# Ternary weight quantisation in half-width slices interleaved with the next pass's normalisation, and the first value-matrix split moved into the score phase

A Trainium2 kernel in raw Bass, reviewed for correctness before it was run.

## The reference

~~~python
import numpy as np
import jax
import jax.numpy as jnp
def _softmax(x, axis=-1):
    return jax.nn.softmax(x, axis=axis)
def _gelu(x):
    return jax.nn.gelu(x, approximate=True)
def _silu(x):
    return jax.nn.silu(x)
def _sigmoid(x):
    return jax.nn.sigmoid(x)
def _layernorm(x, axis=-1, eps=1e-05):
    m = jnp.mean(x, axis=axis, keepdims=True)
    v = jnp.var(x, axis=axis, keepdims=True)
    return (x - m) / jnp.sqrt(v + eps)
def _scatter_add(tgt, idx, src, axis=0):
    return tgt.at[idx].add(src)
def _segment_sum(src, seg, n):
    return jax.ops.segment_sum(src, seg, n)
kernel_name = 'mk_decoder_preln_d1_seqx_r4_f5f559'
def setup_inputs(seed: int=0):
    np.random.seed(seed)
    _w = jnp.asarray
    def _rec_inputs():
        import jax
        import jax.numpy as jnp
        _rk = jax.random.key(seed)
        x = 7.22e-05 + 1 * jax.random.normal(jax.random.fold_in(_rk, 1), (4, 512, 512), jnp.float32)
        _lenS = 512 - jax.random.randint(jax.random.fold_in(_rk, 7), (4,), 0, max(1, 512 // 4) + 1, jnp.int32)
        _lenS2 = 512 - jax.random.randint(jax.random.fold_in(_rk, 8), (4,), 0, max(1, 512 // 4) + 1, jnp.int32)
        _ctx_2048P = jax.random.normal(jax.random.fold_in(_rk, 11), (4, 16, 512), jnp.float32)
        _ctx_2048c = jax.random.dirichlet(jax.random.fold_in(_rk, 511), 0.3 * jnp.ones((16,), jnp.float32), (4, 512))
        _ctx_2048t = jnp.einsum('bsk,bkd->bsd', _ctx_2048c, _ctx_2048P)
        _ctx_2048t = _ctx_2048t * jax.lax.rsqrt(jnp.mean(jnp.square(_ctx_2048t)) + 1e-12) * 0.953939
        ctx_2048 = 4.13588e-05 + 0.999923 * (_ctx_2048t + 0.3 * jax.random.normal(jax.random.fold_in(_rk, 611), (4, 512, 512), jnp.float32))
        return (x, ctx_2048)
    x, ctx_2048 = _rec_inputs()
    def _L0_attn_setup():
        import jax, jax.numpy as jnp
        import numpy as np
        import math
        N_Q = 128
        N_K = 128
        N_V = 128
        D_MODEL = 512
        N_HEADS = 16
        B, T = (8, 1024)
        key = jax.random.key(seed)
        ks = jax.random.split(key, 9)
        s = 0.02
        return {'x': jax.random.normal(ks[0], (B, T, D_MODEL), dtype=jnp.float32), 'Wq': jax.random.normal(ks[1], (D_MODEL, N_Q * N_HEADS), dtype=jnp.float32) * s, 'bq': jnp.zeros((N_Q * N_HEADS,), dtype=jnp.float32), 'Wk': jax.random.normal(ks[2], (D_MODEL, N_K * N_HEADS), dtype=jnp.float32) * s, 'bk': jnp.zeros((N_K * N_HEADS,), dtype=jnp.float32), 'Wv': jax.random.normal(ks[3], (D_MODEL, N_V * N_HEADS), dtype=jnp.float32) * s, 'bv': jnp.zeros((N_V * N_HEADS,), dtype=jnp.float32), 'Wo': jax.random.normal(ks[4], (N_V * N_HEADS, D_MODEL), dtype=jnp.float32) * s, 'bo': jnp.zeros((D_MODEL,), dtype=jnp.float32)}
    _L0_attn_all = _L0_attn_setup()
    _L0_attn_in = {k: v for k, v in _L0_attn_all.items() if k in ('Wq', 'bq', 'Wk', 'bk', 'Wv', 'bv', 'Wo', 'bo')}
    del _L0_attn_all
    def _L0_xattn_setup():
        import jax, jax.numpy as jnp
        import numpy as np
        N_HEAD = 8
        key = jax.random.key(seed)
        k1, k2, k3 = jax.random.split(key, 3)
        B, D, L = (4, 256, 512)
        q = jax.random.normal(k1, (B, D, L), dtype=jnp.float32)
        k = jax.random.normal(k2, (B, D, L), dtype=jnp.float32)
        v = jax.random.normal(k3, (B, D, L), dtype=jnp.float32)
        gamma = jnp.ones((), dtype=jnp.float32)
        return {'q': q, 'k': k, 'v': v, 'gamma': gamma}
    _L0_xattn_all = _L0_xattn_setup()
    _L0_xattn_in = {k: v for k, v in _L0_xattn_all.items() if k in ('gamma',)}
    del _L0_xattn_all
    def _L0_ffn_setup():
        import jax, jax.numpy as jnp
        import numpy as np
        D_MODEL = 512
        HIDDEN = int(2 * D_MODEL * 4 / 3)
        def ternary_quant(w):
            s = jnp.mean(jnp.abs(w))
            q = jnp.clip(jnp.round(w / s), -1.0, 1.0) * s
            return w + jax.lax.stop_gradient(q - w)
        key = jax.random.key(seed)
        k0, k1, k2, k3 = jax.random.split(key, 4)
        x = jax.random.normal(k0, (4, 1024, D_MODEL), dtype=jnp.float32)
        std_in = 1.0 / np.sqrt(D_MODEL)
        std_h = 1.0 / np.sqrt(HIDDEN)
        w1 = jax.random.uniform(k1, (HIDDEN, D_MODEL), jnp.float32, -std_in, std_in)
        w3 = jax.random.uniform(k2, (HIDDEN, D_MODEL), jnp.float32, -std_in, std_in)
        w2 = jax.random.uniform(k3, (D_MODEL, HIDDEN), jnp.float32, -std_h, std_h)
        return {'x': x, 'w1': w1, 'w3': w3, 'w2': w2}
    _L0_ffn_all = _L0_ffn_setup()
    _L0_ffn_in = {k: v for k, v in _L0_ffn_all.items() if k in ('w1', 'w3', 'w2')}
    del _L0_ffn_all
    return {'x': x, 'ctx_2048': ctx_2048, 'L0_attn_Wq': _L0_attn_in['Wq'], 'L0_attn_bq': _L0_attn_in['bq'], 'L0_attn_Wk': _L0_attn_in['Wk'], 'L0_attn_bk': _L0_attn_in['bk'], 'L0_attn_Wv': _L0_attn_in['Wv'], 'L0_attn_bv': _L0_attn_in['bv'], 'L0_attn_Wo': _L0_attn_in['Wo'], 'L0_attn_bo': _L0_attn_in['bo'], 'L0_xattn_gamma': _L0_xattn_in['gamma'], 'L0_ffn_w1': _L0_ffn_in['w1'], 'L0_ffn_w3': _L0_ffn_in['w3'], 'L0_ffn_w2': _L0_ffn_in['w2']}
def reference(x, ctx_2048, L0_attn_Wq, L0_attn_bq, L0_attn_Wk, L0_attn_bk, L0_attn_Wv, L0_attn_bv, L0_attn_Wo, L0_attn_bo, L0_xattn_gamma, L0_ffn_w1, L0_ffn_w3, L0_ffn_w2):
    import jax
    import jax.numpy as jnp
    def _L0_attn_ref(x, Wq, bq, Wk, bk, Wv, bv, Wo, bo):
        import jax, jax.numpy as jnp
        import numpy as np
        import math
        N_Q = 128
        N_K = 128
        N_V = 128
        D_MODEL = 512
        N_HEADS = 16
        B, T = (8, 1024)
        Bx, Tx, _ = x.shape
        q = (x @ Wq + bq).reshape(Bx, Tx, N_Q, N_HEADS)
        k = (x @ Wk + bk).reshape(Bx, Tx, N_K, N_HEADS)
        v = (x @ Wv + bv).reshape(Bx, Tx, N_V, N_HEADS)
        q = jnp.transpose(q, (0, 3, 2, 1))
        k = jnp.transpose(k, (0, 3, 1, 2))
        v = jnp.transpose(v, (0, 3, 2, 1))
        att = jax.nn.softmax(q @ k / math.sqrt(N_K), axis=-1)
        y = att @ v
        y = jnp.transpose(y, (0, 2, 1, 3)).reshape(Bx, -1, N_V * N_HEADS)
        return y @ Wo + bo
    def _L0_xattn_ref(q, k, v, gamma):
        import jax, jax.numpy as jnp
        import numpy as np
        N_HEAD = 8
        B, Dq, Lq = q.shape
        Dv, Lk = (v.shape[-2], v.shape[-1])
        h = N_HEAD
        dq = Dq // h
        dv = Dv // h
        qh = q.reshape(B, h, dq, Lq)
        kh = k.reshape(B, h, dq, Lk)
        vh = v.reshape(B, h, dv, Lk)
        scale = 1.0 / jnp.sqrt(jnp.asarray(dq, dtype=q.dtype))
        qk = jnp.einsum('bhdq,bhdl->bhql', qh, kh) * scale
        sm = jax.nn.softmax(qk, axis=-1)
        ret = jnp.einsum('bhql,bhdl->bhdq', sm, vh)
        ret = ret.reshape(B, Dv, Lq)
        return gamma * ret
    def _L0_ffn_ref(x, w1, w3, w2):
        import jax, jax.numpy as jnp
        import numpy as np
        D_MODEL = 512
        HIDDEN = int(2 * D_MODEL * 4 / 3)
        def ternary_quant(w):
            s = jnp.mean(jnp.abs(w))
            q = jnp.clip(jnp.round(w / s), -1.0, 1.0) * s
            return w + jax.lax.stop_gradient(q - w)
        w1q = ternary_quant(w1)
        w3q = ternary_quant(w3)
        w2q = ternary_quant(w2)
        h1 = jnp.einsum('bsd,hd->bsh', x, w1q)
        h3 = jnp.einsum('bsd,hd->bsh', x, w3q)
        g = jax.nn.silu(h1) * h3
        return jnp.einsum('bsh,dh->bsd', g, w2q)
    x = x + _L0_attn_ref(_layernorm(x, axis=-1), L0_attn_Wq, L0_attn_bq, L0_attn_Wk, L0_attn_bk, L0_attn_Wv, L0_attn_bv, L0_attn_Wo, L0_attn_bo)
    x = x + _L0_xattn_ref(_layernorm(x, axis=-1), ctx_2048, ctx_2048, L0_xattn_gamma)
    x = x + _L0_ffn_ref(_layernorm(x, axis=-1), L0_ffn_w1, L0_ffn_w3, L0_ffn_w2)
    return x
_drawn_inputs = setup_inputs
def setup_inputs(seed=0):
    import zlib
    import numpy as np
    out = dict(_drawn_inputs(seed))
    spreads = {'L0_attn_bq': (0.0, 0.388),
     'L0_attn_bk': (0.0, 0.385),
     'L0_attn_bv': (0.0, 0.8),
     'L0_attn_bo': (0.0, 0.1)}
    factors = {}
    for name, (base, spread) in spreads.items():
        noise = np.random.default_rng([zlib.crc32(name.encode()), seed]).standard_normal(out[name].shape)
        drawn = base * np.exp(spread * noise) if base else spread * noise
        out[name] = jnp.asarray(drawn.astype(out[name].dtype))
    for name, factor in factors.items():
        out[name] = (out[name] * factor).astype(out[name].dtype)
    return out
~~~

## The kernel before

This version passed the check below.

Parts that the change does not touch are left out, as marked.

~~~python
from contextlib import ExitStack
import concourse.bass as bass
from concourse import mybir
F32 = mybir.dt.float32
F32R = mybir.dt.float32r
I32 = mybir.dt.int32
ACT = mybir.ActivationFunctionType
ALU = mybir.AluOpType
AX = mybir.AxisListType.X
P = 128
B, T, C = 4, 512, 512
CK = C // P
TJ = T // P
NH, HG = 16, 4
GROUPS = NH // HG
PB = 2
PASSES = B // PB
EPS = 1e-5
SCALE_A = float(P) ** -0.5
XH, XD = 8, 64
SCALE_X = float(XD) ** -0.5
HID = int(2 * C * 4 / 3)
HC = -(-HID // P)
HP = HC * P
KAPPA = 64.0
WP = 105
WS = HID * C // WP // GROUPS
assert WP * WS * GROUPS == HID * C
TANH_LAG, GATE_LAG = 1, 1
RING_A = 4
LN_PARTS = 3 + TJ
def attention_tiles():
    for i in range(PB):
        for c in range(CK):
            yield "G", 0, i, c
    for p in range(PASSES):
        for g in range(GROUPS):
            for c in range(CK):
                for i in range(PB):
                    yield "M", p, g, c, i
        for j in range(GROUPS):
            for c in range(CK):
                yield "Y", p, j, 0, c
            for c in range(CK):
# ... lines 45 to 52 left out
A = {key: n for n, key in enumerate(attention_tiles())}
# ... lines 54 to 61 left out
def three_passes(pe, out, wh, wl, xh, xl, start, stop, shared=False):
    pe.matmul(out, wh, xh, start=start, stop=False, skip_group_check=shared)
    pe.matmul(out, wh, xl, start=False, stop=False, skip_group_check=shared)
    return pe.matmul(out, wl, xh, start=False, stop=stop, skip_group_check=shared)
def decoder_block(nc, x, ctx, wk, wq, wo, wvt, bk, bq, bv_col, bo, gamma, w1t, w3t, w2t, out):
    x1_dram = nc.dram_tensor("x1_scratch", [B, T, C], F32, kind="Internal").ap()
    stat_dram = nc.dram_tensor("stat_scratch", [B, T, 2], F32, kind="Internal").ap()
    wq_dram = [nc.dram_tensor(f"ternary_scratch{w}", list(v.shape), F32, kind="Internal").ap()
               for w, v in enumerate((w1t, w3t, w2t))]
    w_flat = [v.rearrange("a b -> (a b)").rearrange("(p n) -> p n", p=WP) for v in (w1t, w3t, w2t)]
    wq_flat = [v.rearrange("a b -> (a b)").rearrange("(p n) -> p n", p=WP) for v in wq_dram]
    stack = ExitStack()
    with stack:
        def sem(name):
            return stack.enter_context(nc.semaphore(name))
        s = {}
        for name in (
            "ident", "xn_a0", "xn_b0", "xn_a1", "xn_b1", "raw_a", "raw_b", "row_in", "bv_in", "bo_in", "x_in", "wadd_a", "wadd_b",
            "link", "xn", "ph", "pl_dve", "pl_pool", "a_ready", "a_hi", "a_free",
            "wah", "wal_dve", "wal_pool", "wbh", "wbl",
            "s_done", "s_read", "mx", "nmx", "rinv", "pn", "att_ready", "att_free", "pth", "ptl",
            "out_ready", "out_free", "xbo", "x1_ready", "x1_out",
            "w_abs_in0", "w_abs_in1", "w_abs_in2", "w_raw0", "w_raw1", "w_raw2", "w_abs", "w_sum", "w_q", "w_pad", "w_low",
            "w_stored0", "w_stored1", "w_stored2",
            "x1d_in0", "x1d_in1", "kd_in0", "kd_in1", "gam_in", "w_in", "x2_in", "x2_kept", "r_half", "u0_ready", "u1_ready", "u0_free", "u1_free", "gh2", "gl2", "y_ready", "st_in", "xq", "qh", "ql", "kh", "kl", "vth",
# ... lines 87 to 91 left out
        ident = stack.enter_context(nc.sbuf_tensor("ident", [P, P], F32))
        wsum = stack.enter_context(nc.sbuf_tensor("wsum", [P, 3, GROUPS], F32))
        wmean = stack.enter_context(nc.sbuf_tensor("wmean", [P, 3], F32))
        wthr = stack.enter_context(nc.sbuf_tensor("wthr", [P, 2, 3], F32))
        wscale = stack.enter_context(nc.sbuf_tensor("wscale", [P, 1], F32))
        bst = stack.enter_context(nc.sbuf_tensor("bst", [P, TJ, 6], F32))
        mvar = stack.enter_context(nc.sbuf_tensor("mvar", [P, TJ, 2], F32))
        rstd, ntmp, nvar = (stack.enter_context(nc.sbuf_tensor(n, [P, TJ], F32)) for n in ("rstd", "ntmp", "nvar"))
        stat = stack.enter_context(nc.sbuf_tensor("stat", [P, PB, TJ, 2], F32))
        bvc = stack.enter_context(nc.sbuf_tensor("bvc", [P, NH], F32))
        dv = stack.enter_context(nc.sbuf_tensor("dv", [P, HG], F32))
        mx, nmx, rs, rinv = (stack.enter_context(nc.sbuf_tensor(n, [P, 2, 4], F32)) for n in ("mx", "nmx", "rs", "rinv"))
        bank = [stack.enter_context(nc.psum_tensor(f"bank{i}", [P, 512], F32)) for i in range(8)]
        CREDIT = {"dve": ("y", "u0_free", "u1_free"), "pool": ("gl2",), "sp": ("y_out",)}
        def credit(eng, name):
            for c in CREDIT[name]:
                eng.sem_inc(s[c], 1)
        def gate(eng, name):
            eng.sem_inc(s["gate_" + name], 1)
        mem_a = ExitStack()
        def sa(name, shape, dt=F32):
            return mem_a.enter_context(nc.sbuf_tensor(name, shape, dt))
        mem_w = ExitStack()
        wraw = mem_w.enter_context(nc.sbuf_tensor("wraw", [WP, 3, WS], F32))
        wlow = mem_w.enter_context(nc.sbuf_tensor("wlow", [WP, WS], F32))
        mem_w.close()
        gh, gl = [None] * PB, [None] * PB
        gh[0], gl[0] = sa("gh_0", [P, CK, C], F32R), sa("gl_0", [P, CK, C], F32R)
        mem_n = ExitStack()
        xnf = [mem_n.enter_context(nc.sbuf_tensor(f"xnf{i}", [P, TJ, C], F32)) for i in range(PB)]
        mem_n.close()
        gh[1], gl[1] = sa("gh_1", [P, CK, C], F32R), sa("gl_1", [P, CK, C], F32R)
        raw_a, raw_b = sa("raw_a", [P, CK, 512]), sa("raw_b", [P, CK, 512])
        ph, pl = sa("ph", [P, PB, TJ, C], F32R), sa("pl", [P, PB, TJ, C], F32R)
        wah, wal = sa("wah", [P, CK, 512], F32R), sa("wal", [P, CK, 512], F32R)
        wbh, wbl = sa("wbh", [P, CK, 512], F32R), sa("wbl", [P, CK, 512], F32R)
        ptf = sa("ptf", [P, GROUPS, 2, 512])
        pth, ptl = sa("pth", [P, 2, 512], F32R), sa("ptl", [P, 2, 512], F32R)
        mem_s = ExitStack()
        mh = mem_s.enter_context(nc.sbuf_tensor("mh", [P, 2, PB, 512], F32R))
        ml = mem_s.enter_context(nc.sbuf_tensor("ml", [P, 2, PB, 512], F32R))
        wabs = mem_s.enter_context(nc.sbuf_tensor("wabs", [WP, 3, WS], F32))
        pw = mem_s.enter_context(nc.sbuf_tensor("pw", [P, 2, 512], F32))
# ... lines 135 to 140 left out
        def a_bank(u):
            return bank[u % RING_A]
        def pair_bank(pr):
            return bank[4 + pr]
        def late_bank(n):
            return bank[6 + n % 2]
        def pair(p, g, pr):
            return (p * GROUPS + g) * 2 + pr
        def out_index(p, j, i, a):
            return ((p * GROUPS + j) * PB + i) * HG + a
        def load(p, step):
            return p * 2 * GROUPS + step
        def wal_dve(p, step):
            return 2 * GROUPS * p + 2 * min(step, GROUPS)
        def wal_pool(p, step):
            return 6 * GROUPS * p + (2 * step if step <= GROUPS else 2 * GROUPS + 4 * (step - GROUPS))
        def wadd_a(p, step):
            return CK * (GROUPS * p + step)
        def wadd_b(p, step):
            return CK * load(p, step)
        def wait_a(eng, p, step, c):
            if step < GROUPS and c < 2:
# ... lines 163 to 172 left out
        def sb(name, shape, dt=F32):
            return mem_b.enter_context(nc.sbuf_tensor(name, shape, dt))
# ... lines 175 to 197 left out
        S_TILES = 4 * XH
        T_TILES = XH + 4 * XH + TJ
        U_PIECES = 2 * HC
        LINK_B = 2 + 1 + 12
# ... lines 202 to 221 left out
        def sp_head(sp, b, h):
            slot, n = h % 2, b * XH + h
            if h >= 2 or not isinstance(b, int) or b > 0:
                sp.wait_ge(s["ql"], n - 1)
                gate(sp, "sp")
                sp.wait_ge(s["t_ready"], t_v(b, h - 2) + 1 if h >= 2 else t_v(b - 1, XH - 2 + h) + 1)
            for half in range(2):
                part = slice(XD * half, XD * (half + 1))
                sp.dma_start(x1d[part, slot, :], rows(x1_dram, b)[XD * h:XD * (h + 1), :]).then_inc(s[f"x1d_in{slot}"], 16)
                sp.dma_start(kd[part, slot, :], rows(ctx, b)[XD * h:XD * (h + 1), :]).then_inc(s[f"kd_in{slot}"], 16)
        def sp_stats(sp, b):
            if not isinstance(b, int) or b > 0:
                sp.wait_ge(s["xq"], b * XH)
            for half in range(2):
                sp.dma_start(stx[XD * half:XD * (half + 1)], rows(stat_dram, b).rearrange("(h p) c -> p h c", p=XD)).then_inc(s["st_in"], 16)
        def sp_rows(sp, b, f):
            if b is not None:
# ... lines 239 to 251 left out
        def stage_b_sp(sp):
            last = PASSES - 1
            sp.wait_ge(s["a_ready"], A["Y", last, GROUPS - 1, 1, CK - 1] + 1)
            sp.wait_ge(s["wal_pool"], wal_pool(PASSES, 0))
            sp.wait_ge(s["wbl"], CK * load(PASSES, 0))
# ... lines 257 to 270 left out
            sp.dma_start(w2[:, 0:full, :].bitcast(F32), wq_dram[2][0:full * P, :].rearrange("(c p) n -> p c n", p=P)).then_inc(s["w_in"], 16)
            sp.dma_start(w2[0:chunk_rows(full), full, :].bitcast(F32), wq_dram[2][full * P:HID, :]).then_inc(s["w_in"], 16)
            sp_rows(sp, 1, None)
            with sp.Fori(2, B) as b:
# ... lines 275 to 298 left out
        def pe_sx(pe, b, h, q):
# ... lines 300 to 305 left out
            pe.matmul(s_bank[q % 2][:], lhs, kl[:, h % 2, :], start=False, stop=True).then_inc(s["s_ready"], 1)
        def pe_ret(pe, b, h, half):
            n = b * XH + h
            pe.wait_ge(s["t_free"], t_p(b, h, 2 * half + 1) + 1)
            if half == 0:
                pe_wait(pe, "r_free", n, 1)
# ... lines 312 to 408 left out
        def act_tanh(act, f, piece):
# ... lines 410 to 412 left out
            if w == 0:
                act.wait_ge(s["u0_ready"], n + 1)
                act.wait_ge(s["u0_free"], 1 + n)
                act.activation(th[0:m, :], u_bank[0][0:m, :], ACT.Tanh, scale=wthr[0:m, 0, 0:1]).then_inc(s["tanh"], 1)
        def act_gate(act, f, piece):
            i, w = piece // 2, piece % 2
# ... lines 419 to 462 left out
        def dve_q(dve, b, h):
# ... lines 464 to 467 left out
            dve.tensor_scalar(x1d[:, slot, :], x1d[:, slot, :], stx[:, h, 0:1], stx[:, h, 1:2],
                              ALU.subtract, ALU.mult).then_inc(s["xq"], 1)
        def dve_vt(dve, b, h):
            tb = t_bank[(5 * h - 4 if h else 0) % 2][:].rearrange("p (c n) -> p c n", n=P)
            dve.wait_ge(s["vth"], b * XH + (h + 1))
            dve.tensor_tensor(vts[:, h % 4, :, XD:P], tb[:, :, XD:P], vts[:, h % 4, :, 0:XD].bitcast(F32),
                              ALU.subtract).then_inc(s["t_free"], 1)
        def dve_px(dve, b, h, q):
            tb = t_bank[t_p(0, h, q) % 2][:].rearrange("p (c n) -> p c n", n=P)
            dve.wait_ge(s["pxh"], b * S_TILES + (4 * h + q + 1))
            dve.tensor_tensor(pxl[:, :, q * P:(q + 1) * P], tb, pxh[:, :, q * P:(q + 1) * P].bitcast(F32),
                              ALU.subtract).then_inc(s["t_free"], 1)
        def dve_max(dve, b, h, q):
            dve.wait_ge(s["s_ready"], b * S_TILES + (4 * h + q + 1))
# ... lines 482 to 533 left out
        def dve_x3n(dve, b, t):
            dve.wait_ge(s["t_ready"], t_x3(b, 0))
            dve.tensor_scalar(pe_x[:, t, :], x2[:, t, :], mv_b[:, t, 0:1], rstd_b[:, t:t + 1], ALU.subtract, ALU.mult).then_inc(s["x3n"], 1)
        def dve_x3l(dve, b, t):
            tb = t_bank[t_x3(0, t) % 2][:].rearrange("p (c n) -> p c n", n=P)
            dve.wait_ge(s["x3h"], b * TJ + (t + 1))
            dve.tensor_tensor(x3l[:, :, t * P:(t + 1) * P], tb, x3h[:, :, t * P:(t + 1) * P].bitcast(F32),
                              ALU.subtract).then_inc(s["t_free"], 1)
        def dve_turn(dve, b, f, nxt, between=None):
            for n in range(S_TILES):
# ... lines 544 to 601 left out
        def pool_prep(pool, b, h):
            n, slot = b * XH + h, h % 2
            pool.wait_ge(s["kh"], n + 1)
            pool.tensor_tensor(kl[:, slot, :], kd[:, slot, :], kh[:, slot, :].bitcast(F32), ALU.subtract).then_inc(s["kl"], 1)
            pool.wait_ge(s["qh"], n + 1)
            pool.wait_ge(s["kl"], n + 1)
            pool.tensor_tensor(qst[XD:P, slot, :], x1d[XD:P, slot, :], qst[XD:P, slot, :].bitcast(F32), ALU.subtract).then_inc(s["ql"], 1)
            pool.wait_ge(s["ql"], n + 1)
        def pool_prob(pool, b, h, q):
# ... lines 611 to 613 left out
        def pool_up(pool, f, piece):
            i, w = piece // 2, piece % 2
            if w:
                m = chunk_rows(i)
                pool.wait_ge(s["gh2"], f * HC + (i + 1))
                pool.tensor_tensor(gtl[0:m, i, :], gf[0:m, :], gth[0:m, i, :].bitcast(F32), ALU.subtract).then_inc(s["gl2"], 1)
        def pool_turn(pool, b, f, nxt):
            if isinstance(b, int) and b == 0:
# ... lines 622 to 643 left out
        def halves(ap):
            v = ap.rearrange("(p j) c -> p j c", j=TJ)
            return v[:, 0:2], v[:, 2:4]
        def sp_rows_in(sp, p, i):
            one, two = halves(x[PB * p + i])
            sp.dma_start(xnf[i][:, 0:2], one).then_inc(s[f"xn_a{i}"], 16)
            sp.dma_start(xnf[i][:, 2:4], two).then_inc(s[f"xn_b{i}"], 16)
        def sp_slot_a(sp, p, step):
            wait_raw_a_free(sp, p, step)
            src = wk[step] if step < GROUPS else wo[step - GROUPS]
            sp.dma_start(raw_a[:], src.rearrange("(c p) n -> p c n", p=P)).then_inc(s["raw_a"], 16)
        def sp_slot_b(sp, p, step):
            if p or step:
                sp.wait_ge(s["wbl"], CK * load(p, step))
            src = wq[step].rearrange("(c p) n -> p c n", p=P) if step < GROUPS else wvt[step - GROUPS]
            sp.dma_start(raw_b[:], src).then_inc(s["raw_b"], 16)
        def sp_row(sp, w, b, g):
# ... lines 661 to 667 left out
            b = PB * p + i
            sp.wait_ge(s["x1_ready"], b + 1)
            sp.dma_start(x1_dram[b].rearrange("(p j) c -> p j c", j=TJ), xacc[:, i]).then_inc(s["x1_out"], 16)
            sp.dma_start(stat_dram[b].rearrange("(p j) c -> p j c", j=TJ), stat[:, i]).then_inc(s["x1_out"], 16)
        def sp_magnitudes(sp, q, w):
            if q:
                sp.wait_ge(s["w_abs"], 3 * (q - 1) + w + 1)
            sp.dma_start(wabs[:, w, :], w_flat[w][:, q * WS:(q + 1) * WS]).then_inc(s[f"w_abs_in{w}"], 16)
        def sp_ternary_in(sp, step):
            q, w = divmod(step, 3)
            if q:
                sp.wait_ge(s[f"w_stored{w}"], 16 * q)
            sp.dma_start(wraw[:, w, :], w_flat[w][:, q * WS:(q + 1) * WS]).then_inc(s[f"w_raw{w}"], 16)
        def sp_ternary_out(sp, step):
            q, w = divmod(step, 3)
            sp.wait_ge(s["w_q"], step + 1)
            sp.dma_start(wq_flat[w][:, q * WS:(q + 1) * WS], wraw[:, w, :]).then_inc(s[f"w_stored{w}"], 16)
        def sp_scores(sp, p):
            for g in range(GROUPS):
                sp_slot_a(sp, p, g + 1)
                if g + 1 < GROUPS:
                    sp.wait_ge(s["wadd_b"], wadd_b(p, g + 1))
                    sp_row(sp, wk, bk, g + 1)
                sp_slot_b(sp, p, g + 1)
                if p == 0 and g + 1 < GROUPS:
                    sp_magnitudes(sp, g + 1, 0)
                    sp_magnitudes(sp, g + 1, 1)
                if g + 1 < GROUPS:
                    sp.wait_ge(s["wadd_a"], wadd_a(p, g + 2))
                    sp_row(sp, wq, bq, g + 1)
                if p == 0 and g + 1 < GROUPS:
                    sp_magnitudes(sp, g + 1, 2)
                if p and g == 0:
                    sp_x1_store(sp, 0, 0)
                    sp_x1_store(sp, 0, 1)
            sp.wait_ge(s["wadd_b"], wadd_b(p, GROUPS))
            sp.dma_start(rowb[:, 0, :], bo.rearrange("(a n) -> a n", a=1).to_broadcast([P, C])).then_inc(s["bo_in"], 16)
            for i in range(PB):
                sp_x(sp, p, i)
        def sp_values(sp, p):
            for j in range(GROUPS):
                if j + 1 < GROUPS:
                    sp_slot_a(sp, p, GROUPS + j + 1)
                    sp_slot_b(sp, p, GROUPS + j + 1)
                if p == 0 and j == 0:
                    sp.wait_ge(s["a_ready"], A["M", 0, GROUPS - 1, CK - 1, PB - 1] + 1)
                    for step in range(3):
                        sp_ternary_in(sp, step)
                if p == 0 and j < 2:
                    for step in range(6 * j, 6 * j + 6):
                        sp_ternary_out(sp, step)
                        if 3 <= step + 2 < 3 * GROUPS:
                            sp_ternary_in(sp, step + 2)
                if p == 0 and j == 2:
                    for w in range(3):
                        sp.wait_ge(s[f"w_stored{w}"], 16 * GROUPS)
                    for i in range(PB):
                        sp_rows_in(sp, 1, i)
            if p + 1 < PASSES:
                sp_slot_a(sp, p + 1, 0)
                sp.wait_ge(s["xbo"], PB * TJ * (p + 1))
                sp_row(sp, wk, bk, 0)
                sp_slot_b(sp, p + 1, 0)
                sp.wait_ge(s["wadd_a"], wadd_a(p + 1, 1))
                sp_row(sp, wq, bq, 0)
        block = stack.enter_context(nc.Block())
        @block.sync
        def _(sp):
            credit(sp, "sp")
            gate(sp, "sp")
            for i in range(PB):
# ... lines 739 to 754 left out
        def pe_gram(pe, p, i):
            for c in range(CK):
                u = A["G", p, i, c]
                pe_bank(pe, u)
                for j in range(TJ):
                    if c == 0:
                        if p == 0 and i == 0:
                            pe.wait_ge(s["pl_dve"], j + 1)
                        else:
                            pe.wait_ge(s["pl_pool"], TJ * (PB * p + i - 1) + j + 1)
                    mm = three_passes(pe, a_bank(u)[:], ph[:, i, j, c * P:(c + 1) * P], pl[:, i, j, c * P:(c + 1) * P],
                                      ph[:, i, j, :], pl[:, i, j, :], j == 0, j == TJ - 1)
                mm.then_inc(s["a_ready"], 1)
        def pe_m(pe, p, g, c):
            for i in range(PB):
# ... lines 770 to 773 left out
                for k in range(CK):
                    if c == 0 and i == 0:
                        wait_a(pe, p, g, k)
                    mm = three_passes(pe, a_bank(u)[:], gh[i][:, k, c * P:(c + 1) * P], gl[i][:, k, c * P:(c + 1) * P],
                                      wah[:, k, :], wal[:, k, :], k == 0, k == CK - 1)
                mm.then_inc(s["a_ready"], 1)
        def pe_s(pe, p, g, c):
            pe.wait_ge(s["a_free"], A["M", p, g, c, PB - 1] + 1)
# ... lines 782 to 817 left out
        def pe_y(pe, p, j, i):
            for c in range(CK):
                u = A["Y", p, j, i, c]
                pe_bank(pe, u)
                for t in range(TJ):
                    if c == 0 and i == 0:
                        wait_a(pe, p, GROUPS + j, t)
                    mm = three_passes(pe, a_bank(u)[:], ph[:, i, t, c * P:(c + 1) * P], pl[:, i, t, c * P:(c + 1) * P],
                                      wah[:, t, :], wal[:, t, :], t == 0, t == TJ - 1)
                mm.then_inc(s["a_ready"], 1)
        def pe_r(pe, p, j):
            pe.wait_ge(s["ptl"], GROUPS * p + j + 1)
            pe.wait_ge(s["wbl"], CK * load(p, GROUPS + j + 1))
            for c in range(CK):
                for hp in range(2):
                    u = A["R", p, j, c, hp]
                    pe_bank(pe, u)
                    for h in range(2):
                        col = slice(256 * h, 256 * (h + 1))
                        head, rows_ = 2 * hp + h, slice(c * P, (c + 1) * P)
                        mm = three_passes(pe, a_bank(u)[:, col], wbh[:, head, rows_], wbl[:, head, rows_],
                                          pth[:, hp, col], ptl[:, hp, col], True, True)
                    mm.then_inc(s["a_ready"], 1)
        def pe_out(pe, p, j, i):
            pe.wait_ge(s["a_free"], (A["R", p, j, CK - 1, 1] if i == 0 else A["Y", p, j, i, CK - 1]) + 1)
            for a in range(HG):
                n = out_index(p, j, i, a)
                if j == 0 and i == 0 and a < 2:
                    pe.wait_ge(s["att_free"], pair(p, GROUPS - 1, 1) + 1)
                else:
                    pe.wait_ge(s["out_free"], n - 1)
                q = a % 2 * 256 + i * P
# ... lines 850 to 872 left out
                pe_values(pe, p)
            stage_b_pe(pe)
        def act_rows(act, p, i):
            if p:
                act.wait_ge(s["a_ready"], A["Y", p - 1, GROUPS - 1, i, CK - 1] + 1)
            for j in range(TJ):
                act.wait_ge(s["xn"], TJ * (PB * p + i) + j + 1)
                act.activation(ph[:, i, j, :], xnf[i][:, j, :], ACT.Copy).then_inc(s["ph"], 1)
        def act_high(act, dst, u):
            act.wait_ge(s["a_ready"], u + 1)
            act.activation(dst, a_bank(u)[:], ACT.Copy).then_inc(s["a_hi"], 1)
        def act_gram(act, p, i, cs=range(CK)):
            for c in cs:
                act_high(act, gh[i][:, c, :], A["G", p, i, c])
        def act_split_a(act, p, step):
            if step < GROUPS:
                act.wait_ge(s["wadd_a"], wadd_a(p, step + 1))
            act.wait_ge(s["raw_a"], 16 * (load(p, step) + 1))
            if step > GROUPS:
                act.wait_ge(s["a_ready"], A["Y", p, step - GROUPS - 1, 1, CK - 1] + 1)
            elif step:
                act.wait_ge(s["a_ready"], A["M", p, step - 1, CK - 1, 1] + 1)
            elif p:
                act.wait_ge(s["a_ready"], A["Y", p - 1, GROUPS - 1, 1, CK - 1] + 1)
            for c in range(CK):
                act.activation(wah[:, c, :], raw_a[:, c, :], ACT.Copy).then_inc(s["wah"], 1)
        def act_split_b(act, p, step):
            if step > GROUPS:
                act.wait_ge(s["a_ready"], A["R", p, step - GROUPS - 1, CK - 1, 1] + 1)
            elif step:
                act.wait_ge(s["s_done"], pair(p, step - 1, 1) + 1)
            elif p:
                act.wait_ge(s["a_ready"], A["R", p - 1, GROUPS - 1, CK - 1, 1] + 1)
            for c in range(CK):
                act.wait_ge(s["wadd_b"], wadd_b(p, step) + c + 1)
# ... lines 908 to 919 left out
                                       bias=nmx[:, pr, q:q + 1], scale=SCALE_A, accum_out=rs[:, pr, q:q + 1])
                e.then_inc(s["s_read"], 1)
        def act_magnitude(act, q, w):
            act.wait_ge(s[f"w_abs_in{w}"], 16 * (q + 1))
            act.activation(wabs[:, w, :], wabs[:, w, :], ACT.Abs, accum_out=wsum[0:WP, w, q:q + 1]).then_inc(s["w_abs"], 1)
        def act_scores(act, p):
            for g in range(GROUPS):
                for c in range(CK):
                    for i in range(PB):
                        act_high(act, mh[:, c % 2, i, :], A["M", p, g, c, i])
                    if p == 0 and c:
                        act_magnitude(act, g, c - 1)
                act_split_a(act, p, g + 1)
                if g:
                    act_t(act, p, g - 1)
                act_attention(act, p, g)
                act_split_b(act, p, g + 1)
        def act_matrix(act, p, j):
            act.wait_ge(s["att_free"], pair(p, j, 1) + 1)
            act.activation(pth[:], ptf[:, j], ACT.Copy).then_inc(s["pth"], 1)
        def act_values(act, p):
            act_matrix(act, p, 0)
            for j in range(GROUPS):
                last, further = j == GROUPS - 1, p + 1 < PASSES
                for c in range(CK):
                    act_high(act, yh[:, 0, c, :], A["Y", p, j, 0, c])
                if j == 0:
                    act_t(act, p, GROUPS - 1)
                for c in range(CK):
                    for hp in range(2):
                        act_high(act, rh[:, c, hp, :], A["R", p, j, c, hp])
                if last and further:
                    act_rows(act, p + 1, 0)
                if not last:
                    act_matrix(act, p, j + 1)
                for c in range(CK):
                    act_high(act, yh[:, 1, c, :], A["Y", p, j, 1, c])
                if not last:
                    act_split_a(act, p, GROUPS + j + 1)
                    act_split_b(act, p, GROUPS + j + 1)
                elif further:
                    act_rows(act, p + 1, 1)
                    act_split_a(act, p + 1, 0)
# ... lines 963 to 981 left out
        def make_link(dve, name, chain):
            def link(ins):
                chain[0] += 1
                ins.then_inc(s[name], 1)
                dve.wait_ge(s[name], chain[0])
            return link
        def dve_stats(dve, link, src, part):
            if part < 2:
                for j in (2 * part, 2 * part + 1):
                    link(dve.bn_stats(bst[:, j, :], src[:, j, :]))
            else:
# ... lines 993 to 995 left out
                newton_rsqrt(dve, link, rstd[:], ntmp[:], nvar[:])
        def dve_normalise(dve, link, p, i, part):
            if part < 2:
                dve.wait_ge(s[("xn_a", "xn_b")[part] + str(i)], 16 * (p + 1))
# ... lines 1000 to 1006 left out
        def dve_low(dve, dst, high, u):
            dve.wait_ge(s["a_hi"], u + 1)
            dve.tensor_tensor(dst, a_bank(u)[:], high.bitcast(F32), ALU.subtract).then_inc(s["a_free"], 1)
        def dve_gram(dve, p, i):
            for c in range(CK):
# ... lines 1012 to 1027 left out
        def dve_split_a(dve, p, g):
            for c in range(2):
                dve.wait_ge(s["wah"], CK * load(p, g) + c + 1)
                dve.tensor_tensor(wal[:, c, :], raw_a[:, c, :], wah[:, c, :].bitcast(F32), ALU.subtract).then_inc(s["wal_dve"], 1)
        def dve_maxima(dve, p, g):
            for pr in range(2):
# ... lines 1034 to 1047 left out
        def dve_scores(dve, link, p):
            for g in range(GROUPS):
                for c in range(CK):
# ... lines 1051 to 1054 left out
                    if c == 2 and g + 1 < GROUPS:
                        dve_bias(dve, link, p, g + 1, "a")
                    elif c == 2:
                        dve_bias_v(dve, link, p, 0)
                if g + 1 < GROUPS:
                    dve_split_a(dve, p, g + 1)
                dve_maxima(dve, p, g)
                if g + 1 < GROUPS:
                    dve_bias(dve, link, p, g + 1, "b")
                dve_shares(dve, p, g)
            if p == 0:
                dve_weight_sums(dve)
        def dve_out(dve, p, j, i, a):
            n = out_index(p, j, i, a)
            if j == 0:
                dve.wait_ge(s["xbo"], (p * PB + i) * TJ + a + 1)
            dve.wait_ge(s["out_ready"], n + 1)
            dve.tensor_tensor(xacc[:, i, a, :], xacc[:, i, a, :], late_bank(n)[:], ALU.add).then_inc(s["out_free"], 1)
        def dve_between(dve, link, p, j, n):
            if p == 0 and j < 2 and n < 12:
                dve_ternary(dve, 6 * j + n // 2, n % 2)
            if p == 0 and j == 2 and n < PB * LN_PARTS:
                dve_normalise(dve, link, p + 1, n // LN_PARTS, n % LN_PARTS)
        def dve_values(dve, link, p):
            for j in range(GROUPS):
                last, further = j == GROUPS - 1, p + 1 < PASSES
                for c in range(CK):
                    dve_low(dve, yl[:, 0, c, :], yh[:, 0, c, :], A["Y", p, j, 0, c])
                    if j:
                        dve_between(dve, link, p, j - 1, 3 * CK + c)
                for c in range(CK):
                    for hp in range(2):
                        dve_low(dve, rl[:, c, hp, :], rh[:, c, hp, :], A["R", p, j, c, hp])
                if p == 0 and j == 0:
                    dve_weight_means(dve, link)
                if not last:
                    dve_bias_v(dve, link, p, j + 1)
                for c in range(CK):
                    dve_low(dve, yl[:, 1, c, :], yh[:, 1, c, :], A["Y", p, j, 1, c])
                    dve_between(dve, link, p, j, c)
                if last and further:
# ... lines 1096 to 1106 left out
                        dve_x1(dve, link, p, 0, a)
                    dve_out(dve, p, j, 1, a)
                    dve_between(dve, link, p, j, 2 * CK + a)
        def dve_weight_sums(dve):
            dve.wait_ge(s["w_abs"], 3 * GROUPS)
            dve.reduce_sum(wmean[:], wsum[:], axis=AX).then_inc(s["w_sum"], 1)
        def dve_weight_means(dve, link):
            dve.wait_ge(s["w_sum"], 2)
            link(dve.tensor_scalar(wmean[:], wthr[:, 0, :], 1.0 / (HID * C), None, ALU.mult))
            link(dve.tensor_scalar(wthr[:, 0, :], wmean[:], 0.5, None, ALU.mult))
            link(dve.tensor_scalar(wthr[:, 1, :], wmean[:], -0.5, None, ALU.mult))
            link(dve.tensor_tensor(wscale[:], wthr[:, 0, 0:1], wmean[:, 1:2], ALU.mult))
        def dve_ternary(dve, step, half):
            q, w = divmod(step, 3)
            if half == 0:
                dve.wait_ge(s[f"w_raw{w}"], 16 * (q + 1))
                if step:
                    dve.wait_ge(s["w_q"], step)
                dve.tensor_scalar(wlow[:], wraw[:, w, :], wthr[0:WP, 1, w:w + 1], None, ALU.is_lt).then_inc(s["w_low"], 1)
            else:
                dve.wait_ge(s["w_low"], step + 1)
                dve.scalar_tensor_tensor(wraw[:, w, :], wraw[:, w, :], wthr[0:WP, 0, w:w + 1], wlow[:],
                                         ALU.is_gt, ALU.subtract).then_inc(s["w_q"], 1)
        def dve_x1(dve, link, p, i, part):
            if part == 0:
                dve.wait_ge(s["out_free"], out_index(p, GROUPS - 1, i, HG - 1) + 1)
            if part < 3:
                dve_stats(dve, link, xacc[:, i], part)
            else:
                link(dve.tensor_copy(stat[:, i, :, 0], mvar[:, :, 0]))
                dve.tensor_scalar(stat[:, i, :, 1], rstd[:], SCALE_X, None, ALU.mult).then_inc(s["x1_ready"], 1)
                dve.wait_ge(s["x1_ready"], PB * p + i + 1)
        @block.vector
        def _(dve):
            credit(dve, "dve")
            link = make_link(dve, "link", chain)
            for part in range(LN_PARTS):
                dve_normalise(dve, link, 0, 0, part)
            for j in range(TJ):
                dve.wait_ge(s["ph"], j + 1)
                dve.tensor_tensor(pl[:, 0, j, :], xnf[0][:, j, :], ph[:, 0, j, :].bitcast(F32), ALU.subtract).then_inc(s["pl_dve"], 1)
            for part in range(LN_PARTS):
                dve_normalise(dve, link, 0, 1, part)
            dve_gram(dve, 0, 0)
            dve_bias(dve, link, 0, 0, "a")
# ... lines 1152 to 1159 left out
        def pool_rows(pool, p, i):
            for j in range(TJ):
                pool.wait_ge(s["ph"], TJ * (PB * p + i) + j + 1)
                pool.tensor_tensor(pl[:, i, j, :], xnf[i][:, j, :], ph[:, i, j, :].bitcast(F32), ALU.subtract).then_inc(s["pl_pool"], 1)
        def pool_split_a(pool, p, step):
            for c in range(2 if step < GROUPS else 0, CK):
                pool.wait_ge(s["wah"], CK * load(p, step) + c + 1)
                pool.tensor_tensor(wal[:, c, :], raw_a[:, c, :], wah[:, c, :].bitcast(F32), ALU.subtract).then_inc(s["wal_pool"], 1)
        def pool_split_b(pool, p, step):
            for c in range(CK):
                pool.wait_ge(s["wbh"], CK * load(p, step) + c + 1)
                pool.tensor_tensor(wbl[:, c, :], raw_b[:, c, :], wbh[:, c, :].bitcast(F32), ALU.subtract).then_inc(s["wbl"], 1)
        def pool_matrix(pool, p, j):
            pool.wait_ge(s["pth"], GROUPS * p + j + 1)
            pool.tensor_tensor(ptl[:], ptf[:, j], pth[:].bitcast(F32), ALU.subtract).then_inc(s["ptl"], 1)
        def pool_scores(pool, p):
            for g in range(GROUPS):
                pool_split_a(pool, p, g + 1)
                pool_split_b(pool, p, g + 1)
        def pool_bo(pool, p):
            pool.wait_ge(s["bo_in"], 16 * (p + 1))
            pool.wait_ge(s["x_in"], 16 * PB * (p + 1))
            for i in range(PB):
                for j in range(TJ):
                    pool.tensor_tensor(xacc[:, i, j, :], xacc[:, i, j, :], rowb[:, 0, :], ALU.add).then_inc(s["xbo"], 1)
        def pool_values(pool, p):
            pool_matrix(pool, p, 0)
            if p == 0:
                pool.wait_ge(s["w_sum"], 1)
                pool.partition_all_reduce(wthr[:, 0, :], wmean[:], P, bass.bass_isa.ReduceOp.add).then_inc(s["w_sum"], 1)
            pool_bo(pool, p)
            for j in range(GROUPS):
# ... lines 1192 to 1194 left out
                if not last:
                    pool_matrix(pool, p, j + 1)
                    pool_split_a(pool, p, GROUPS + j + 1)
                    pool_split_b(pool, p, GROUPS + j + 1)
                elif further:
                    pool_rows(pool, p + 1, 1)
                    pool_split_a(pool, p + 1, 0)
# ... lines 1202 to 1217 left out
def kernel(x, ctx_2048, L0_attn_Wq, L0_attn_bq, L0_attn_Wk, L0_attn_bk, L0_attn_Wv, L0_attn_bv, L0_attn_Wo, L0_attn_bo,
# ... lines 1219 to 1222 left out
    D = np.asarray(L0_attn_Wq).shape[0]
# ... lines 1224 to 1239 left out
    args = [nc.dram_tensor("in_" + k, v.shape, mybir.dt.from_np(v.dtype), kind="ExternalInput").ap() for k, v in arrays.items()]
    out = nc.dram_tensor("out_0", (B, T, C), F32, kind="ExternalOutput").ap()
# ... lines 1242 to 1245 left out
~~~

## The change

The ternary staging buffers are halved, so that they fit inside `gh_0` and `gl_0` and no longer overlap `xnf`. The rows of the second pass can then be loaded at the start of the value phase. Their normalisation is interleaved with 24 smaller quantisation steps in the vector engine's free slots. The high/low split of the first attention matrix moves forward into the last score group, so that the value phase starts with that operand ready.

~~~diff
--- before.py
+++ after.py
@@ -28,8 +28,13 @@
 assert WP * WS * GROUPS == HID * C
 TANH_LAG, GATE_LAG = 1, 1
 RING_A = 4
 LN_PARTS = 3 + TJ
+WT = WS // 2
+TERNARY = 3 * HID * C // WP // WT
+SLOTS = 3 * CK + CK - 1
+def ternary_steps(j):
+    return [k // 3 * 2 + k % 3 for k in range(SLOTS * j, SLOTS * (j + 1)) if k % 3 < 2 and k // 3 * 2 < TERNARY]
 def attention_tiles():
     for i in range(PB):
         for c in range(CK):
             yield "G", 0, i, c
@@ -111,10 +116,10 @@
         mem_a = ExitStack()
         def sa(name, shape, dt=F32):
             return mem_a.enter_context(nc.sbuf_tensor(name, shape, dt))
         mem_w = ExitStack()
-        wraw = mem_w.enter_context(nc.sbuf_tensor("wraw", [WP, 3, WS], F32))
-        wlow = mem_w.enter_context(nc.sbuf_tensor("wlow", [WP, WS], F32))
+        wraw = mem_w.enter_context(nc.sbuf_tensor("wraw", [WP, 3, WT], F32))
+        wlow = mem_w.enter_context(nc.sbuf_tensor("wlow", [WP, WT], F32))
         mem_w.close()
         gh, gl = [None] * PB, [None] * PB
         gh[0], gl[0] = sa("gh_0", [P, CK, C], F32R), sa("gl_0", [P, CK, C], F32R)
         mem_n = ExitStack()
@@ -676,13 +681,13 @@
         def sp_ternary_in(sp, step):
             q, w = divmod(step, 3)
             if q:
                 sp.wait_ge(s[f"w_stored{w}"], 16 * q)
-            sp.dma_start(wraw[:, w, :], w_flat[w][:, q * WS:(q + 1) * WS]).then_inc(s[f"w_raw{w}"], 16)
+            sp.dma_start(wraw[:, w, :], w_flat[w][:, q * WT:(q + 1) * WT]).then_inc(s[f"w_raw{w}"], 16)
         def sp_ternary_out(sp, step):
             q, w = divmod(step, 3)
             sp.wait_ge(s["w_q"], step + 1)
-            sp.dma_start(wq_flat[w][:, q * WS:(q + 1) * WS], wraw[:, w, :]).then_inc(s[f"w_stored{w}"], 16)
+            sp.dma_start(wq_flat[w][:, q * WT:(q + 1) * WT], wraw[:, w, :]).then_inc(s[f"w_stored{w}"], 16)
         def sp_scores(sp, p):
             for g in range(GROUPS):
                 sp_slot_a(sp, p, g + 1)
                 if g + 1 < GROUPS:
@@ -704,26 +709,24 @@
             sp.dma_start(rowb[:, 0, :], bo.rearrange("(a n) -> a n", a=1).to_broadcast([P, C])).then_inc(s["bo_in"], 16)
             for i in range(PB):
                 sp_x(sp, p, i)
         def sp_values(sp, p):
+            if p == 0:
+                sp.wait_ge(s["a_ready"], A["M", 0, GROUPS - 1, CK - 1, PB - 1] + 1)
+                for step in range(3):
+                    sp_ternary_in(sp, step)
             for j in range(GROUPS):
                 if j + 1 < GROUPS:
                     sp_slot_a(sp, p, GROUPS + j + 1)
                     sp_slot_b(sp, p, GROUPS + j + 1)
                 if p == 0 and j == 0:
-                    sp.wait_ge(s["a_ready"], A["M", 0, GROUPS - 1, CK - 1, PB - 1] + 1)
-                    for step in range(3):
-                        sp_ternary_in(sp, step)
-                if p == 0 and j < 2:
-                    for step in range(6 * j, 6 * j + 6):
-                        sp_ternary_out(sp, step)
-                        if 3 <= step + 2 < 3 * GROUPS:
-                            sp_ternary_in(sp, step + 2)
-                if p == 0 and j == 2:
-                    for w in range(3):
-                        sp.wait_ge(s[f"w_stored{w}"], 16 * GROUPS)
                     for i in range(PB):
                         sp_rows_in(sp, 1, i)
+                if p == 0:
+                    for step in ternary_steps(j):
+                        sp_ternary_out(sp, step)
+                        if 3 <= step + 2 < TERNARY:
+                            sp_ternary_in(sp, step + 2)
             if p + 1 < PASSES:
                 sp_slot_a(sp, p + 1, 0)
                 sp.wait_ge(s["xbo"], PB * TJ * (p + 1))
                 sp_row(sp, wk, bk, 0)
@@ -881,8 +884,11 @@
         def act_high(act, dst, u):
             act.wait_ge(s["a_ready"], u + 1)
             act.activation(dst, a_bank(u)[:], ACT.Copy).then_inc(s["a_hi"], 1)
         def act_gram(act, p, i, cs=range(CK)):
+            if p and i == 0:
+                for w in range(3):
+                    act.wait_ge(s[f"w_stored{w}"], 16 * (TERNARY // 3))
             for c in cs:
                 act_high(act, gh[i][:, c, :], A["G", p, i, c])
         def act_split_a(act, p, step):
             if step < GROUPS:
@@ -928,8 +934,10 @@
                     for i in range(PB):
                         act_high(act, mh[:, c % 2, i, :], A["M", p, g, c, i])
                     if p == 0 and c:
                         act_magnitude(act, g, c - 1)
+                if g == GROUPS - 1:
+                    act_matrix(act, p, 0)
                 act_split_a(act, p, g + 1)
                 if g:
                     act_t(act, p, g - 1)
                 act_attention(act, p, g)
@@ -937,9 +945,8 @@
         def act_matrix(act, p, j):
             act.wait_ge(s["att_free"], pair(p, j, 1) + 1)
             act.activation(pth[:], ptf[:, j], ACT.Copy).then_inc(s["pth"], 1)
         def act_values(act, p):
-            act_matrix(act, p, 0)
             for j in range(GROUPS):
                 last, further = j == GROUPS - 1, p + 1 < PASSES
                 for c in range(CK):
                     act_high(act, yh[:, 0, c, :], A["Y", p, j, 0, c])
@@ -1070,18 +1077,22 @@
                 dve.wait_ge(s["xbo"], (p * PB + i) * TJ + a + 1)
             dve.wait_ge(s["out_ready"], n + 1)
             dve.tensor_tensor(xacc[:, i, a, :], xacc[:, i, a, :], late_bank(n)[:], ALU.add).then_inc(s["out_free"], 1)
         def dve_between(dve, link, p, j, n):
-            if p == 0 and j < 2 and n < 12:
-                dve_ternary(dve, 6 * j + n // 2, n % 2)
-            if p == 0 and j == 2 and n < PB * LN_PARTS:
-                dve_normalise(dve, link, p + 1, n // LN_PARTS, n % LN_PARTS)
+            if p == 0:
+                k = SLOTS * j + n
+                if k // 3 * 2 < TERNARY and k % 3 < 2:
+                    dve_ternary(dve, k // 3 * 2 + k % 3)
+                elif k // 3 * 2 < TERNARY:
+                    dve_normalise(dve, link, p + 1, k // 3 // LN_PARTS, k // 3 % LN_PARTS)
+                elif k - TERNARY < PB * LN_PARTS:
+                    dve_normalise(dve, link, p + 1, (k - TERNARY) // LN_PARTS, (k - TERNARY) % LN_PARTS)
         def dve_values(dve, link, p):
             for j in range(GROUPS):
                 last, further = j == GROUPS - 1, p + 1 < PASSES
                 for c in range(CK):
                     dve_low(dve, yl[:, 0, c, :], yh[:, 0, c, :], A["Y", p, j, 0, c])
-                    if j:
+                    if j and c + 1 < CK:
                         dve_between(dve, link, p, j - 1, 3 * CK + c)
                 for c in range(CK):
                     for hp in range(2):
                         dve_low(dve, rl[:, c, hp, :], rh[:, c, hp, :], A["R", p, j, c, hp])
@@ -1115,19 +1126,17 @@
             link(dve.tensor_scalar(wmean[:], wthr[:, 0, :], 1.0 / (HID * C), None, ALU.mult))
             link(dve.tensor_scalar(wthr[:, 0, :], wmean[:], 0.5, None, ALU.mult))
             link(dve.tensor_scalar(wthr[:, 1, :], wmean[:], -0.5, None, ALU.mult))
             link(dve.tensor_tensor(wscale[:], wthr[:, 0, 0:1], wmean[:, 1:2], ALU.mult))
-        def dve_ternary(dve, step, half):
+        def dve_ternary(dve, step):
             q, w = divmod(step, 3)
-            if half == 0:
-                dve.wait_ge(s[f"w_raw{w}"], 16 * (q + 1))
-                if step:
-                    dve.wait_ge(s["w_q"], step)
-                dve.tensor_scalar(wlow[:], wraw[:, w, :], wthr[0:WP, 1, w:w + 1], None, ALU.is_lt).then_inc(s["w_low"], 1)
-            else:
-                dve.wait_ge(s["w_low"], step + 1)
-                dve.scalar_tensor_tensor(wraw[:, w, :], wraw[:, w, :], wthr[0:WP, 0, w:w + 1], wlow[:],
-                                         ALU.is_gt, ALU.subtract).then_inc(s["w_q"], 1)
+            dve.wait_ge(s[f"w_raw{w}"], 16 * (q + 1))
+            if step:
+                dve.wait_ge(s["w_q"], step)
+            dve.tensor_scalar(wlow[:], wraw[:, w, :], wthr[0:WP, 1, w:w + 1], None, ALU.is_lt).then_inc(s["w_low"], 1)
+            dve.wait_ge(s["w_low"], step + 1)
+            dve.scalar_tensor_tensor(wraw[:, w, :], wraw[:, w, :], wthr[0:WP, 0, w:w + 1], wlow[:],
+                                     ALU.is_gt, ALU.subtract).then_inc(s["w_q"], 1)
         def dve_x1(dve, link, p, i, part):
             if part == 0:
                 dve.wait_ge(s["out_free"], out_index(p, GROUPS - 1, i, HG - 1) + 1)
             if part < 3:
@@ -1173,8 +1182,10 @@
             pool.wait_ge(s["pth"], GROUPS * p + j + 1)
             pool.tensor_tensor(ptl[:], ptf[:, j], pth[:].bitcast(F32), ALU.subtract).then_inc(s["ptl"], 1)
         def pool_scores(pool, p):
             for g in range(GROUPS):
+                if g == GROUPS - 1:
+                    pool_matrix(pool, p, 0)
                 pool_split_a(pool, p, g + 1)
                 pool_split_b(pool, p, g + 1)
         def pool_bo(pool, p):
             pool.wait_ge(s["bo_in"], 16 * (p + 1))
~~~

## The check

The check is the build for the chip, then a run in the instruction-level simulator with its race detector on. The run must end, and the outputs must be finite and agree with the reference within bounds. The ways it can end:

A. it passes
B. a data race: two accesses to the same memory (SBUF, PSUM or DRAM) that nothing orders, a PSUM bank conflict among them
C. a semaphore race: a wait that different increments can meet, or an increment or clear that is not ordered with a wait and can change what the wait sees
D. deadlock or hang: instructions wait on each other for ever, whether the build finds the cycle, the simulator stops, or the run times out
E. NaN or inf turns up in an output or on the way
F. wrong values: finite, but they differ from the reference by more than the check allows
G. a read of memory that was never written or still holds another tile's data, or an access out of bounds
H. the build refuses the kernel: no space, an operand or instruction that the hardware rules do not allow, or a check of the builder such as low-precision accumulation
I. the chip stops the program with an error

## The review, before the run

**Sizes.** `HID*C` is 698880, so `WS` = 1664, `WT` = 832, `TERNARY` = 24 and `SLOTS` = 15. The last slice ends at 8·832 = 6656, the full row. `wraw` plus `wlow` take 9984 + 3328 = 13312 bytes per partition. That is inside the 16384 bytes of `gh_0`/`gl_0`, so `xnf` is clear of them.

**Slot arithmetic.** `ternary_steps` gives 0–9, 10–19, 20–23 and none. `dve_between` runs the same steps at k < 36 with k%3 < 2. Normalise parts 0–11 fall on k%3 == 2, and parts 12 and 13 on k = 36 and 37. With `c + 1 < CK`, n stops at 14, so no k repeats. Safe.

**SP against DVE.** Steps 8 and 9 run inside the j=1 Y loop, while SP is still in its j=0 iteration. Those Y tiles need load step 5, which SP issued earlier in j=0. The rows for k=2 are issued before SP's first `w_q` wait. `sp_ternary_in(step + 2)` always precedes its use. No cycle found.

**Reuse of `gh`/`gl`.**
- The loads of `wraw` and `xnf` follow the wait on the last M tile, so every PE read of `gh`/`gl` is over.
- In pass 1 `act_gram` waits for `w_stored` ≥ 128 = 16·8 on all three semaphores before writing `gh[0]`.
- `gl[0]` follows through `a_hi`.
- The stage B reads of `wq_dram` are ordered through ACT, DVE, PE and `a_ready`.

**`w_raw` and `w_stored` counts.** One load and one store per w are in flight at a time. Safe.

**`pth`, first split.** `act_matrix(act, p, 0)` moves to g=3 and leaves `act_values`. Its `att_free` wait concerns group 0, evacuated two groups earlier. `pth`/`ptl` come from `sa`, outside the score scratch. ACT still makes four `pth` increments per pass.

**`ptl`, the least trusted place.** `pool_scores` gains `pool_matrix(pool, p, 0)` at g=3. No hunk touches `pool_values`, which still opens with `pool_matrix(pool, p, 0)`. Pool therefore writes `ptl` five times per pass, against four waits in `pe_r`.

In pass 0:
- The first call brings `ptl` to 1.
- Pool then runs `pool_split_a(0,4)` and `pool_split_b(0,4)`, bringing `wbl` to 20.
- Pool then writes `ptl` again. Its only wait, `pth` ≥ 1, is already met.
- `pe_r(0,0)` waits for `ptl` ≥ 1 and `wbl` ≥ 20. Both hold before the second write.
- PE then reads `ptl[:, hp, col]` with nothing ordering it against that write.

Other paths do not close this gap:
- `pe_bank` leads only to DVE and ACT.
- Pool's next signals are `w_sum` and `xbo`. DVE consumes them only after the R tiles, in `dve_weight_means` and `dve_out`.

The Trainium skill's architecture overview says that engines run in parallel and synchronise only through semaphores, so program order on Pool does not help PE.

The duplicate also reads `pth`. ACT's `act_matrix(p, 1)` overwrites `pth` after the R(0,0) tiles, and those no longer depend on the duplicate. That is a second unordered pair.

The surplus increment also makes later thresholds early. `pe_r(0,1)` wants `ptl` ≥ 2, which the duplicate supplies. There the `wbl` ≥ 24 wait still covers it, because Pool runs `pool_matrix(0,1)` before `pool_split_b(0,5)`. Pass 1 repeats the fault.

The duplicate recomputes `ptf[:, 0] - pth`, normally the same bytes, so wrong values are unlikely. `>=` waits with extra increments cannot hang. Every `ptl` increment comes from Pool in order, so the semaphore itself is not contested. A race detector should report the Pool write against the PE read.

Chances: A 6%, B 86%, C 3%, D 2%, E 0.5%, F 1%, G 0.5%, H 0.5%, I 0.5%.

Forecast: B

## The result

The version failed with a data race.

~~~text
RaceCondition: Single-core race (core 0)
WRITE(ptl) without proper synchronization with prior op WRITE(ptl) which is Pool instruction #37, but this WRITE is only synchronized with Pool instructions through #36.
Prior Instruction I-12012 :  PL TensorTensor wait:S[s_pth]>=1 out=[dt.float32r@ptl_set:[[1024, 128], [1, 1024]]] in=[dt.float32@ptf_set:[[4096, 128], [1, 1024]], dt.float32@pth_set:[[1024, 128], [1, 1024]]] op=AluOpType.subtract  update:S[s_ptl]++1
Current Instruction I-12030 :  PL TensorTensor wait:S[s_pth]>=1 out=[dt.float32r@ptl_set:[[1024, 128], [1, 1024]]] in=[dt.float32@ptf_set:[[4096, 128], [1, 1024]], dt.float32@pth_set:[[1024, 128], [1, 1024]]] op=AluOpType.subtract  update:S[s_ptl]++1
~~~

## The repair

A later version passed the same check. Against the failing version:

~~~diff
--- before.py
+++ after.py
@@ -27,19 +27,19 @@
 WS = HID * C // WP // GROUPS
 assert WP * WS * GROUPS == HID * C
 TANH_LAG, GATE_LAG = 1, 1
 RING_A = 4
 LN_PARTS = 3 + TJ
 WT = WS // 2
 TERNARY = 3 * HID * C // WP // WT
 SLOTS = 3 * CK + CK - 1
 def ternary_steps(j):
-    return [k // 3 * 2 + k % 3 for k in range(SLOTS * j, SLOTS * (j + 1)) if k % 3 < 2 and k // 3 * 2 < TERNARY]
+    return [k // 3 * 2 + k % 3 for k in range(max(0, SLOTS * j - CK + 1), SLOTS * j + 3 * CK) if k % 3 < 2 and k // 3 * 2 < TERNARY]
 def attention_tiles():
     for i in range(PB):
         for c in range(CK):
             yield "G", 0, i, c
     for p in range(PASSES):
         for g in range(GROUPS):
             for c in range(CK):
                 for i in range(PB):
                     yield "M", p, g, c, i
@@ -1188,19 +1188,18 @@
                 pool_split_a(pool, p, g + 1)
                 pool_split_b(pool, p, g + 1)
         def pool_bo(pool, p):
             pool.wait_ge(s["bo_in"], 16 * (p + 1))
             pool.wait_ge(s["x_in"], 16 * PB * (p + 1))
             for i in range(PB):
                 for j in range(TJ):
                     pool.tensor_tensor(xacc[:, i, j, :], xacc[:, i, j, :], rowb[:, 0, :], ALU.add).then_inc(s["xbo"], 1)
         def pool_values(pool, p):
-            pool_matrix(pool, p, 0)
             if p == 0:
                 pool.wait_ge(s["w_sum"], 1)
                 pool.partition_all_reduce(wthr[:, 0, :], wmean[:], P, bass.bass_isa.ReduceOp.add).then_inc(s["w_sum"], 1)
             pool_bo(pool, p)
             for j in range(GROUPS):
                 last, further = j == GROUPS - 1, p + 1 < PASSES
                 if last and further:
                     pool_rows(pool, p + 1, 0)
                 if not last:
~~~

## Which parts matter

Each of these was run through the same check:

- only the part of the repair at lines 36 to 36 (from `return [k // 3 * 2 + k % 3 for k in range(SLOTS * j, SLOTS * (j + 1)) `) of the failing version: failed with a data race, as before
- only the part of the repair at lines 1197 to 1197 (from `pool_matrix(pool, p, 0)`) of the failing version: passed the check

## Why

**The fault.** The change adds a call in `pool_scores`:

`if g == GROUPS - 1:`
`pool_matrix(pool, p, 0)`

It leaves the old call at the top of `pool_values`. On ACT the matching move was completed: `act_matrix(act, p, 0)` was added to `act_scores` and removed from `act_values`. Pool therefore splits matrix 0 twice in each pass, while ACT produces `pth` for it once.

**How the message comes about.** `pool_matrix` waits for `pth` at `GROUPS * p + j + 1`. The value 1 occurs only for p = 0, j = 0. Both instructions in the message carry `wait:S[s_pth]>=1`, so both are `pool_matrix(pool, 0, 0)`.

The numbering agrees. At g = 3 the first call is followed by `pool_split_a(pool, 0, 4)` and `pool_split_b(pool, 0, 4)`, four waits and four subtractions each, and then by the second call's wait and subtraction. If each wait takes its own number, that is 8 + 8 + 2 = 18, the distance from I-12012 to I-12030.

The second call's wait is already met by the increment that released the first call. It therefore says nothing about whether the first write, Pool instruction #37, has finished. The waits in between, on `wah` and `wbh`, do not say so either.

The tool's #36 fits `pool_split_b(pool, 0, 3)`, the Pool work just before the first call. Its last increment brings `wbl` to 16, which is what `sp_slot_b(sp, 0, 4)` waits for before it loads the data behind the later `wbh` increments. Some links of that chain are in omitted lines. Nothing that Pool waits on before the second write depends on `ptl` reaching 1.

With one call per matrix the order exists. `act_matrix(act, p, j + 1)` comes after ACT's waits for the R tiles, PE makes those tiles after `pe.wait_ge(s["ptl"], GROUPS * p + j + 1)`, and the next `pool_matrix` waits for the `pth` that ACT then increments. The duplicate bypasses this loop.

By the same reading, the duplicate is also unordered with PE's read of `ptl` in `pe_r`, and ACT's later write of `pth` is unordered with the duplicate's read. The one report printed does not show those pairs.

**The repair.** Deleting `pool_matrix(pool, p, 0)` from `pool_values` is the part that decides. Alone, it passed. It is a cure: the redundant write and its surplus `ptl` increment are gone, so four increments per pass again face four waits.

The new `ternary_steps` range has nothing to do with the race; alone, it failed as before. The old ranges gave SP steps 0–9, 10–19 and 20–23. The new ones give 0–7, 8–17 and 18–23. That moves steps 8, 9, 18 and 19 to the SP iteration in which DVE runs them, since slots with n ≥ 12 run in the next j. Any effect on speed is not run.

**Not settled.** Whether the detector would also have flagged the PE and `pth` pairs, and whether pass 1 fails in the same way, is not run.

## On a chip

The reported pair would probably do no harm: both writes compute `ptf[:, 0]` minus `pth`, normally from the same inputs, and the Trainium skill's GPSIMD Engine Reference gives each Pool core its own 16 partitions, so the same core makes both writes to any one partition. Harm could come from PE's read of `ptl` being disturbed by the rewrite of equal bytes, and nothing shown measures it. The surplus `ptl` increment also meets the later `ptl` waits of `pe_r` early, which leaves the order there to the `wbl` waits beside them. This rests on that page and the code; nothing was run on a chip.

## The review in hindsight

The review chose the right letter and the right lines. The deciding step was to compare the hunks of the two engines: "No hunk touches `pool_values`, which still opens with `pool_matrix(pool, p, 0)`." It then counted five `ptl` increments against four waits and saw that the duplicate's wait on `pth` was already met.

One prediction was off: "A race detector should report the Pool write against the PE read." The tool reported Pool's second write against Pool's first. The review asked only what ordered the duplicate against other engines and did not test the two Pool writes against each other. The code gave a hint that an engine's own program order is not relied on: `make_link` has DVE wait for its own increments, and `pool_prep` ends with `pool.wait_ge(s["ql"], n + 1)` after Pool's own increment of `ql`.

The review's clearance of the slot arithmetic, the `gh`/`gl` reuse and the SP-to-DVE order agrees with the run in which only the duplicate call was removed, which passed with the original `ternary_steps`.

## What to carry to other kernels

When a step is moved to an earlier phase, check on every engine that takes part that the old call is gone, and count increments against waits per pass. A repeated instruction behind the same `>=` wait that released its first copy gains from that wait no order behind the first copy. Ask what orders two writes of one buffer even when the same engine issues both; the detector here did not accept Pool's program order.
